# A change to a kernel

A Trainium2 kernel in Tile for eight cores. Each change is traced through the code before it is run; then its result is given, and at the end why.

## The inputs

From the reference program:

~~~python
kernel_name = 'mk_decoder_postln_d1_seqx_r4_f4fd8a'
~~~

The reference program's inputs, by name, type and shape, before any split over the cores:

~~~text
x: bfloat16 [4, 512, 512]
fside_BxS2xS2_0: bfloat16 [4, 512, 512]
ctx_1024: bfloat16 [4, 512, 256]
L0_attn_Wqkv: bfloat16 [512, 1536]
L0_attn_bqkv: bfloat16 [1536]
L0_attn_Wo: bfloat16 [512, 512]
L0_attn_bo: bfloat16 [512]
L0_ffn_gate_w: bfloat16 [16, 512]
L0_ffn_expert_bias: bfloat16 [16]
L0_ffn_w1: bfloat16 [16, 512, 352]
L0_ffn_w2: bfloat16 [16, 352, 512]
L0_ffn_w3: bfloat16 [16, 512, 352]
L0_ffn_sw1: bfloat16 [512, 704]
L0_ffn_sw2: bfloat16 [704, 512]
L0_ffn_sw3: bfloat16 [512, 704]
~~~

## The kernel

This version passes the check below.

~~~python
import numpy as np
import concourse.bass as bass
from concourse import mybir
from concourse.masks import make_identity
BF = mybir.dt.bfloat16
F32 = mybir.dt.float32
F16 = mybir.dt.float16
OP = mybir.AluOpType
AF = mybir.ActivationFunctionType
AX = mybir.AxisListType
MAGIC = 1536.0
EPS_Q = 1e-6
GROUPS = [list(range(8))]
def input_shard_spec():
    b = ("core_a", "core_b")
    return {"x": (b, None, None), "fside_BxS2xS2_0": (b, None, None), "ctx_1024": (b, None, None)}
class K:
    def __init__(self, tc, ins, outs):
        self.tc, self.nc, self.ins, self.out = tc, tc.nc, ins, outs[0]
        self.n = 0
    def ps(self, shape, dt=F32):
        self.n += 1
        return self.psum.tile(shape, dt, tag="ps", name=f"ps{self.n}")
    def t(self, shape, dt, name, bufs=None, tag=None):
        self.n += 1
        kw = {} if bufs is None else {"bufs": bufs}
        return self.pool.tile(shape, dt, name=f"{name}_{self.n}", tag=tag or f"{name}_{self.n}", **kw)
    def copy(self, out, in_, eng):
        if eng == "v":
            self.nc.vector.tensor_copy(out, in_)
        else:
            self.nc.scalar.activation(out, in_, AF.Copy)
    def ag(self, o, i):
        tc = self.tc
        with tc.collective(replica_groups=GROUPS, shared_outs=[o], sems=1) as cc:
            (recv,) = cc.sems
            inc = cc.remote_dma_broadcast_einops(o, i, remote_sem=recv, repeat="R p f -> S p R f")
            cc.wait_inc(recv, 16, acquire=[o])
def kernel(tc, ins, outs):
    nc = tc.nc
    k = K(tc, ins, outs)
    V, S, G, T = nc.vector, nc.scalar, nc.gpsimd, nc.tensor
    out = outs[0]
    hmask = np.zeros((2, 128, 256), np.float32)
    for h in range(2):
        p = np.arange(128)[:, None]
        kk = np.arange(256)[None, :]
        hmask[h] = np.where(kk <= 2 * p + h, 0.0, -30000.0)
    import ml_dtypes
    mask_d = nc.inline_tensor(hmask.astype(ml_dtypes.bfloat16), name="cmask")
    selm = np.zeros((4, 128, 8), np.float32)
    for b in range(4):
        selm[b, :, 2 * b : 2 * b + 2] = 1.0
    sel_d = nc.inline_tensor(selm, name="cselm")
    exq = np.zeros((16, 28, 128), np.float32)
    slot_of = {}
    ns = 0
    chunk_slot = []
    for c in range(44):
        es = sorted({(128 * c + p) // 352 for p in range(128)})
        key = (es[0], (128 * c) % 352 if len(es) > 1 else -1)
        if key not in slot_of:
            slot_of[key] = ns
            for p in range(128):
                exq[(128 * c + p) // 352, ns, p] = 1.0
            ns += 1
        chunk_slot.append(slot_of[key])
    NS = ns
    exp_d = nc.inline_tensor(exq[:, :NS].astype(ml_dtypes.bfloat16), name="cexp")
    pid = nc.sync.partition_id()
    par = pid % 2
    bat = pid // 2
    with tc.sbuf_pool(name="sb", bufs=1) as pool, tc.psum_pool(name="psum", bufs=8) as psum:
        k.pool, k.psum = pool, psum
        t, ps = k.t, k.ps
        xk = t([128, 4, 512], BF, "xk", tag="T4a")
        xo = t([128, 2, 512], BF, "xo")
        nc.sync.dma_start(out=xk[:], in_=ins["x"][0].rearrange("(j p) d -> p j d", p=128))
        nc.sync.dma_start(
            out=xo[:],
            in_=ins["x"].rearrange("b (t p two) d -> (b two) p t d", two=2, p=128)[bass.ds(par, 1)].rearrange("o p t d -> p (o t) d"),
        )
        wqkv = t([128, 4, 1536], BF, "wqkv", tag="T16")
        wq_v = ins["L0_attn_Wqkv"][:].rearrange("(c p) n -> p c n", p=128)
        for c in range(4):
            nc.sync.dma_start(out=wqkv[:, c, :], in_=wq_v[:, c, :])
        b12 = t([12, 128], BF, "b12")
        nc.scalar.dma_start(out=b12[:], in_=ins["L0_attn_bqkv"][:].rearrange("(c p) -> c p", p=128))
        bv = t([1, 512], BF, "bv")
        nc.scalar.dma_start(out=bv[:], in_=ins["L0_attn_bqkv"][1024:1536].rearrange("(o n) -> o n", o=1))
        bo = t([1, 512], BF, "bo")
        nc.scalar.dma_start(out=bo[:], in_=ins["L0_attn_bo"][:].rearrange("(o n) -> o n", o=1))
        maskq = t([128, 256], BF, "maskq")
        nc.sync.dma_start(out=maskq[:], in_=mask_d[bass.ds(par, 1)].rearrange("o p n -> p (o n)"))
        wo = t([128, 4, 512], BF, "wo", tag="T4d")
        nc.sync.dma_start(out=wo[:], in_=ins["L0_attn_Wo"][:].rearrange("(c p) n -> p c n", p=128))
        w1q = t([128, 4, 512], BF, "w1q", tag="w1q")
        nc.sync.dma_start(out=w1q[:], in_=ins["fside_BxS2xS2_0"][0].rearrange("(c p) n -> p c n", p=128))
        w2q = t([128, 4, 256], BF, "w2q")
        nc.sync.dma_start(out=w2q[:], in_=ins["ctx_1024"][0].rearrange("(c p) n -> p c n", p=128))
        selt = t([128, 8], F32, "selt")
        nc.sync.dma_start(out=selt[:], in_=sel_d[bass.ds(bat, 1)].rearrange("o p n -> p (o n)"))
        gw = t([16, 512], BF, "gw")
        nc.scalar.dma_start(out=gw[:], in_=ins["L0_ffn_gate_w"][:])
        eb = t([1, 16], BF, "eb")
        nc.scalar.dma_start(out=eb[:], in_=ins["L0_ffn_expert_bias"][:].rearrange("(o n) -> o n", o=1))
        SW1 = t([128, 4, 704], BF, "SW1")
        SW3 = t([128, 4, 704], BF, "SW3")
        SW2 = t([128, 6, 512], BF, "SW2")
        nc.sync.dma_start(out=SW1[:], in_=ins["L0_ffn_sw1"][:].rearrange("(c p) n -> p c n", p=128))
        nc.sync.dma_start(out=SW3[:], in_=ins["L0_ffn_sw3"][:].rearrange("(c p) n -> p c n", p=128))
        nc.sync.dma_start(out=SW2[:, 0:5, :], in_=ins["L0_ffn_sw2"][0:640, :].rearrange("(c p) n -> p c n", p=128))
        nc.sync.dma_start(out=SW2[0:64, 5, :], in_=ins["L0_ffn_sw2"][640:704, :])
        W1, W3, W2 = [], [], []
        w2v = ins["L0_ffn_w2"][:].rearrange("e i d -> (e i) d").rearrange("(c p) d -> p c d", p=128)
        for g in range(4):
            W1.append(t([128, 4, 1408], BF, "W1", bufs=3, tag="W1"))
            W3.append(t([128, 4, 1408], BF, "W3", bufs=3, tag="W3"))
            W2.append(t([128, 11, 512], BF, "W2", bufs=3, tag="W2"))
            for e in range(4):
                nc.sync.dma_start(out=W1[g][:, :, 352 * e : 352 * (e + 1)], in_=ins["L0_ffn_w1"][4 * g + e].rearrange("(c p) i -> p c i", p=128))
                nc.sync.dma_start(out=W3[g][:, :, 352 * e : 352 * (e + 1)], in_=ins["L0_ffn_w3"][4 * g + e].rearrange("(c p) i -> p c i", p=128))
            nc.sync.dma_start(out=W2[g][:, 0:6, :], in_=w2v[:, 11 * g : 11 * g + 6, :])
            nc.sync.dma_start(out=W2[g][:, 6:11, :], in_=w2v[:, 11 * g + 6 : 11 * g + 11, :])
        idb = t([128, 128], BF, "idb")
        make_identity(nc, idb[:])
        idf = t([128, 128], F32, "idf")
        make_identity(nc, idf[:])
        idh = t([128, 128], F16, "idh")
        make_identity(nc, idh[:])
        onesr = t([1, 128], BF, "onesr")
        V.memset(onesr[:], 1.0)
        onesf = t([128, 128], F32, "onesf")
        V.memset(onesf[:], 1.0)
        mhalf = t([128, 4], F32, "mhalf")
        V.memset(mhalf[:], -0.5)
        phalf = t([128, 4], F32, "phalf")
        V.memset(phalf[:], 0.5)
        magic = t([128, 1], F32, "magic")
        V.memset(magic[:], MAGIC)
        bT = t([128, 12], F32, "bT")
        p_ = ps([128, 12], BF)
        T.transpose(p_[:], b12[:], idb[0:12, 0:12])
        V.tensor_copy(bT[:], p_[:])
        xT = t([128, 4, 512], BF, "xT", tag="T4b")
        xoT = t([128, 4, 256], BF, "xoT", tag="hq1")
        for c in range(4):
            p_ = ps([128, 4, 128], BF)
            for j in range(4):
                T.transpose(p_[:, j, :], xk[:, j, 128 * c : 128 * c + 128], idb[:])
            k.copy(xT[:, c, :], p_[:].rearrange("p j n -> p (j n)"), "v" if c % 2 else "s")
        for c2 in range(2):
            p_ = ps([128, 2, 2, 128], BF)
            for ci in range(2):
                c = 2 * c2 + ci
                for j in range(2):
                    T.transpose(p_[:, ci, j, :], xo[:, j, 128 * c : 128 * c + 128], idb[:])
            k.copy(xoT[:, 2 * c2 : 2 * c2 + 2, :], p_[:].rearrange("p c j n -> p c (j n)"), "v" if c2 else "s")
        qT = t([128, 4, 256], BF, "qT", tag="hq0")
        kT = t([128, 4, 512], BF, "kT", tag="T4c")
        va = t([128, 4, 16, 33], BF, "va", tag="T7")
        V.memset(va[:, :, :, 32:33], 1.0)
        sc_q = 1.0 / float(np.sqrt(32.0))
        for c in range(4):
            p_ = ps([128, 256])
            for d in range(4):
                T.matmul(p_[:], lhsT=wqkv[:, d, 128 * c : 128 * c + 128], rhs=xoT[:, d, :], start=d == 0, stop=d == 3)
            V.tensor_scalar(qT[:, c, :], p_[:], bT[:, c : c + 1], sc_q, OP.add, OP.mult)
            p_ = ps([128, 512])
            for d in range(4):
                T.matmul(p_[:], lhsT=wqkv[:, d, 512 + 128 * c : 512 + 128 * c + 128], rhs=xT[:, d, :], start=d == 0, stop=d == 3)
            S.activation(kT[:, c, :], p_[:], AF.Identity, bias=bT[:, 4 + c : 5 + c])
        for j in range(4):
            p_ = ps([128, 512])
            for d in range(4):
                T.matmul(p_[:], lhsT=xT[:, d, 128 * j : 128 * j + 128], rhs=wqkv[:, d, 1024:1536], start=d == 0, stop=False)
            T.matmul(p_[:], lhsT=onesr[:], rhs=bv[:], start=False, stop=True)
            V.tensor_copy(va[:, j, :, 0:32], p_[:].rearrange("p (h n) -> p h n", h=16))
        ao = t([128, 2, 16, 32], BF, "ao", tag="ao")
        for tt in range(2):
            nk = 256 * (tt + 1)
            nj = nk // 128
            for h in range(16):
                c, r = h // 4, 32 * (h % 4)
                s_ = ps([128, nk])
                T.matmul(s_[:, nk - 256 :], lhsT=idb[:], rhs=maskq[:], start=True, stop=False, skip_group_check=True)
                T.matmul(s_[:], lhsT=qT[r : r + 32, c, 128 * tt : 128 * tt + 128], rhs=kT[r : r + 32, c, 0:nk], start=False, stop=True, skip_group_check=True)
                nm = t([128, 1], F32, "nm", bufs=4, tag="nm")
                V.tensor_reduce(nm[:], s_[:], AX.X, OP.max, negate=True)
                pe = t([128, 512], BF, "pe", bufs=3, tag="pe")
                S.activation(pe[:, 0:nk], s_[:], AF.Exp, bias=nm[:])
                pt_ = ps([128, 4, 128], BF)
                for j in range(nj):
                    T.transpose(pt_[:, j, :], pe[:, 128 * j : 128 * j + 128], idb[:])
                pt = t([128, 4, 128], BF, "pt", bufs=3, tag="pt")
                k.copy(pt[:, 0:nj, :], pt_[:, 0:nj, :], "v" if h % 2 else "s")
                o_ = ps([128, 33])
                for j in range(nj):
                    T.matmul(o_[:], lhsT=pt[:, j, :], rhs=va[:, j, h, :], start=j == 0, stop=j == nj - 1)
                rs = t([128, 1], F32, "rs", bufs=4, tag="rs")
                V.reciprocal(rs[:], o_[:, 32:33])
                V.tensor_scalar(ao[:, tt, h, :], o_[:, 0:32], rs[:], None, OP.mult)
        def layernorm(src_tiles, dst):
            st = t([128, 2, 6], F32, "st")
            mv = t([128, 2, 2], F32, "mv")
            rstd = t([128, 2], F32, "rstd")
            for i in range(2):
                V.bn_stats(st[:, i, :], src_tiles[i])
                V.bn_aggr(mv[:, i, :], st[:, i, :])
            ve = t([128, 2], F32, "ve")
            V.tensor_scalar(ve[:], mv[:, :, 1], 1e-5, None, OP.add)
            G.tensor_tensor(rstd[:], ve[:], mhalf[:, 0:2], OP.pow)
            for i in range(2):
                V.tensor_scalar(dst[:, i, :], src_tiles[i], mv[:, i, 0:1], rstd[:, i : i + 1], OP.subtract, OP.mult)
        aoT = t([128, 4, 256], BF, "aoT", tag="aoT")
        for c2 in range(2):
            p_ = ps([128, 2, 2, 128], BF)
            for ci in range(2):
                for j in range(2):
                    T.transpose(p_[:, ci, j, :], ao[:, j].rearrange("p h n -> p (h n)")[:, 128 * (2 * c2 + ci) : 128 * (2 * c2 + ci) + 128], idb[:])
            k.copy(aoT[:, 2 * c2 : 2 * c2 + 2, :], p_[:].rearrange("p c j n -> p c (j n)"), "v" if c2 else "s")
        x1p = t([128, 2, 512], F32, "x1p", tag="T4a")
        for tt in range(2):
            p_ = ps([128, 512])
            for c in range(4):
                T.matmul(p_[:], lhsT=aoT[:, c, 128 * tt : 128 * tt + 128], rhs=wo[:, c, :], start=c == 0, stop=False)
            T.matmul(p_[:], lhsT=onesr[:], rhs=bo[:], start=False, stop=True)
            V.tensor_tensor(x1p[:, tt, :], p_[:], xo[:, tt, :], OP.add)
        x1 = t([128, 2, 512], F32, "x1")
        layernorm([x1p[:, 0, :], x1p[:, 1, :]], x1)
        def amax_cols(src, n, nd, dt, ident, cols, tagn):
            per = 512 // (128 * n) if dt == F32 else 1024 // (128 * n)
            nch = nd // 128
            for c0 in range(0, nch, per):
                m = min(per, nch - c0)
                p_ = ps([128, m, n, 128], dt)
                for c in range(m):
                    for i in range(n):
                        T.transpose(p_[:, c, i, :], src[i][:, 128 * (c0 + c) : 128 * (c0 + c) + 128], ident[:])
                V.tensor_reduce(cols[:, c0 : c0 + m], p_[:].rearrange("p c i n -> p c (i n)"), AX.X, OP.max, apply_absolute_value=True)
        def w_inv_amax(wq, nd, tagn):
            nc4 = nd // 128
            a = t([128, nc4], F32, f"wam{tagn}")
            amax_cols([wq[:, i, :] for i in range(4)], 4, nd, BF, idb, a[:], f"w{tagn}")
            r = t([128, nc4], F32, f"wri{tagn}")
            V.tensor_scalar(r[:], a[:], EPS_Q, None, OP.max)
            V.reciprocal(r[:], r[:])
            return r
        rw1 = w_inv_amax(w1q, 512, "a")
        rw2 = w_inv_amax(w2q, 256, "b")
        def bcast_row(col, n, tagn):
            p_ = ps([128, n, 128])
            for c in range(n):
                dg = t([128, 128], F32, "dg", bufs=3, tag="dg")
                V.tensor_scalar(dg[:], idf[:], col[:, c : c + 1], None, OP.mult)
                T.matmul(p_[:, c, :], lhsT=onesf[:], rhs=dg[:], start=True, stop=True)
            return p_[:].rearrange("p a b -> p (a b)")
        def smooth_quant(xs_in, wq, rw, nd, tagn):
            nch = nd // 128
            send = t([128, nch], F32, f"send{tagn}")
            amax_cols(xs_in, 2, nd, F32, idf, send[:], f"x{tagn}")
            allm = t([128, 8, nch], F32, f"allm{tagn}")
            k.ag(allm[:], send[:])
            am = t([128, nch, 8], F32, f"amm{tagn}")
            V.tensor_tensor(am[:], allm[:].rearrange("p r c -> p c r"), selt[:].unsqueeze(1).to_broadcast([128, nch, 8]), OP.mult)
            ax = t([128, nch], F32, f"ax{tagn}")
            V.tensor_reduce(ax[:], am[:], AX.X, OP.max)
            raw = t([128, nch], F32, f"raw{tagn}")
            V.scalar_tensor_tensor(raw[:], ax[:], EPS_Q, rw[:], OP.max, OP.mult)
            sv = t([128, nch], F32, f"sv{tagn}")
            G.tensor_tensor(sv[:], raw[:], phalf[:, 0:nch], OP.pow)
            V.tensor_scalar(sv[:], sv[:], EPS_Q, None, OP.max)
            rv = t([128, nch], F32, f"rv{tagn}")
            V.reciprocal(rv[:], sv[:])
            s_row = bcast_row(sv, nch, f"s{tagn}")
            r_row = bcast_row(rv, nch, f"r{tagn}")
            scales = t([128, 6], F32, f"scl{tagn}")
            def quant(src, row, idx):
                y = t([128, nd], F32, "y", bufs=2, tag="y")
                V.tensor_tensor(y[:], src, row, OP.mult)
                mx = t([128, 1], F32, f"mx{tagn}", bufs=3, tag=f"mx{tagn}")
                V.tensor_reduce(mx[:], y[:], AX.X, OP.max, apply_absolute_value=True)
                V.tensor_scalar(scales[:, idx : idx + 1], mx[:], EPS_Q, 1.0 / 127.0, OP.max, OP.mult)
                inv = t([128, 1], F32, f"inv{tagn}", bufs=3, tag=f"inv{tagn}")
                V.reciprocal(inv[:], scales[:, idx : idx + 1])
                q = t([128, nd], F16, "q", bufs=2, tag="q")
                S.activation(q[:], y[:], AF.Identity, bias=magic[:], scale=inv[:])
                return q
            xqT = t([128, nch, 2, 128], BF, f"xqT{tagn}", tag="xqT")
            wqT = t([128, nch, 4, 128], BF, f"wqT{tagn}", tag="wqT")
            def flip(q, dstT, i, eng):
                p_ = ps([128, nch, 128], F16)
                for c in range(nch):
                    T.transpose(p_[:, c, :], q[:, 128 * c : 128 * c + 128], idh[:])
                if eng == "v":
                    V.tensor_scalar(dstT[:, :, i, :], p_[:], -MAGIC, None, OP.add)
                else:
                    S.activation(dstT[:, :, i, :], p_[:], AF.Copy, bias=-MAGIC)
            for i in range(4):
                flip(quant(wq[:, i, :], s_row, 2 + i), wqT, i, "s")
            for i in range(2):
                flip(quant(xs_in[i], r_row, i), xqT, i, "s")
            wrow = bcast_row(scales[:, 2:6], 4, f"w{tagn}")
            wr = t([128, 512], F32, "wr", tag="wr")
            S.activation(wr[:], wrow, AF.Copy)
            hs = []
            for i in range(2):
                p_ = ps([128, 512])
                for c in range(nch):
                    T.matmul(p_[:], lhsT=xqT[:, c, i, :], rhs=wqT[:, c].rearrange("p a b -> p (a b)"), start=c == 0, stop=c == nch - 1)
                h_ = t([128, 512], F32, f"hq{i}", tag=f"hq{i}")
                V.scalar_tensor_tensor(h_[:], p_[:], scales[:, i : i + 1], wr[:], OP.mult, OP.mult)
                hs.append(h_)
            return hs
        h1 = smooth_quant([x1[:, 0, :], x1[:, 1, :]], w1q, rw1, 512, "1")
        a = t([128, 2, 256], F32, "a", tag="aoT")
        for i in range(2):
            sg = t([128, 256], F32, "sg", bufs=2, tag="y")
            S.activation(sg[:], h1[i][:, 0:256], AF.Silu)
            V.tensor_tensor(a[:, i, :], sg[:], h1[i][:, 256:512], OP.mult)
        h2 = smooth_quant([a[:, 0, :], a[:, 1, :]], w2q, rw2, 256, "2")
        x2p = t([128, 2, 512], F32, "x2p", tag="T4b")
        for i in range(2):
            V.tensor_tensor(x2p[:, i, :], h2[i][:], x1[:, i, :], OP.add)
        x2 = t([128, 2, 512], F32, "x2", tag="T4d")
        layernorm([x2p[:, 0, :], x2p[:, 1, :]], x2)
        gwT = t([128, 4, 16], F32, "gwT")
        p_ = ps([128, 4, 16], BF)
        for c in range(4):
            T.transpose(p_[:, c, :], gw[:, 128 * c : 128 * c + 128], idb[0:16, 0:16])
        V.tensor_copy(gwT[:], p_[:])
        ebr = t([128, 16], F32, "ebr")
        p_ = ps([128, 16])
        T.matmul(p_[:], lhsT=onesr[:], rhs=eb[:], start=True, stop=True)
        V.tensor_copy(ebr[:], p_[:])
        x2Tf = t([128, 4, 256], F32, "x2Tf", tag="T4c")
        x2T = t([128, 4, 256], BF, "x2T", tag="w1q")
        for c2 in range(2):
            p_ = ps([128, 2, 2, 128])
            for ci in range(2):
                c = 2 * c2 + ci
                for j in range(2):
                    T.transpose(p_[:, ci, j, :], x2[:, j, 128 * c : 128 * c + 128], idf[:])
            S.activation(x2T[:, 2 * c2 : 2 * c2 + 2, :], p_[:].rearrange("p c j n -> p c (j n)"), AF.Copy)
            V.tensor_copy(x2Tf[:, 2 * c2 : 2 * c2 + 2, :], p_[:].rearrange("p c j n -> p c (j n)"))
        lg = ps([128, 2, 16])
        for j in range(2):
            for c in range(4):
                T.matmul(lg[:, j, :], lhsT=x2Tf[:, c, 128 * j : 128 * j + 128], rhs=gwT[:, c, :], start=c == 0, stop=c == 3)
        sc = t([128, 2, 16], F32, "sc")
        S.activation(sc[:], lg[:], AF.Sigmoid)
        scb = t([128, 2, 16], F32, "scb")
        V.tensor_tensor(scb[:], sc[:], ebr[:].unsqueeze(1).to_broadcast([128, 2, 16]), OP.add)
        gm = t([128, 2, 8], F32, "gm")
        V.memset(gm[:], -1e30)
        V.tensor_reduce(gm[:, :, 0:4], scb[:].rearrange("p t (g e) -> p t g e", g=4), AX.X, OP.max)
        top = t([128, 2, 8], F32, "top")
        gsel = t([128, 2, 4], F32, "gsel")
        msk = t([128, 2, 16], F32, "msk")
        sel = t([128, 2, 16], F32, "sel")
        top4 = t([128, 2, 8], F32, "top4")
        for j in range(2):
            V.max(top[:, j, :], gm[:, j, :])
            V.tensor_scalar(gsel[:, j, :], gm[:, j, 0:4], top[:, j, 1:2], 1.0, OP.is_ge, OP.subtract)
        V.scalar_tensor_tensor(
            msk[:].rearrange("p t (g e) -> p (t g) e", g=4),
            gsel[:].rearrange("p t g -> p (t g)").unsqueeze(2).to_broadcast([128, 8, 4]),
            1e30,
            scb[:].rearrange("p t (g e) -> p (t g) e", g=4),
            OP.mult,
            OP.add,
        )
        wsum = t([128, 2], F32, "wsum")
        cw = t([128, 2, 16], F32, "cw")
        for j in range(2):
            V.max(top4[:, j, :], msk[:, j, :])
            V.scalar_tensor_tensor(sel[:, j, :], msk[:, j, :], top4[:, j, 3:4], sc[:, j, :], OP.is_ge, OP.mult)
        V.tensor_reduce(wsum[:], sel[:], AX.X, OP.add)
        V.reciprocal(wsum[:], wsum[:])
        V.tensor_tensor(cw[:], sel[:], wsum[:].unsqueeze(2).to_broadcast([128, 2, 16]), OP.mult)
        cwT = t([16, 256], BF, "cwT")
        p_ = ps([16, 2, 128])
        for j in range(2):
            T.transpose(p_[:, j, :], cw[:, j, :], idf[:])
        V.tensor_copy(cwT[:], p_[:].rearrange("p j n -> p (j n)"))
        exm = t([16, NS, 128], BF, "exm", tag="T7")
        nc.gpsimd.dma_start(out=exm[:], in_=exp_d[:])
        cwB = t([128, NS, 256], BF, "cwB", tag="T16")
        yps = [psum.tile([128, 512], F32, tag="yacc", name=f"yacc{i}", bufs=2) for i in range(2)] if False else [ps([128, 512]) for _ in range(2)]
        def up(w1, w3, lo, n, cwslot):
            p_ = ps([128, 2, 256])
            for m, w in ((0, w1), (1, w3)):
                for d in range(4):
                    T.matmul(p_[0:n, m, :], lhsT=w[:, d, lo : lo + n], rhs=x2T[:, d, :], start=d == 0, stop=d == 3)
            sg = t([128, 256], BF, "sgc", bufs=3, tag="dg")
            S.activation(sg[0:n], p_[0:n, 0, :], AF.Silu)
            h_ = t([128, 256], BF, "hc", bufs=3, tag="pe")
            V.tensor_tensor(h_[0:n], p_[0:n, 1, :], sg[0:n], OP.mult)
            if cwslot is None:
                return h_
            h2_ = t([128, 256], BF, "hw", bufs=3, tag="pt")
            V.tensor_tensor(h2_[:], h_[:], cwB[:, cwslot, :], OP.mult)
            return h2_
        def down(h_, n, w, first, last):
            for j in range(2):
                T.matmul(yps[j][:], lhsT=h_[0:n, 128 * j : 128 * j + 128], rhs=w, start=first, stop=last)
        def bc(s):
            n = min(2, NS - s)
            p_ = ps([128, 2, 256])
            for i in range(n):
                T.matmul(p_[:, i, :], lhsT=exm[:, s + i, :], rhs=cwT[:], start=True, stop=True)
            S.activation(cwB[:, s : s + n, :], p_[:, 0:n, :], AF.Copy)
        work = [("s", c) for c in range(6)] + [("e", c) for c in range(44)]
        prev = None
        for idx, (kind, c) in enumerate(work):
            if kind == "s":
                n = 128 if c < 5 else 64
                cur = (up(SW1, SW3, 128 * c, n, None), n, SW2[0:n, c, :])
            else:
                if c == 0:
                    for s in range(0, NS, 2):
                        bc(s)
                cur = (up(W1[c // 11], W3[c // 11], 128 * (c % 11), 128, chunk_slot[c]), 128, W2[c // 11][:, c % 11, :])
            if prev is not None:
                down(*prev, idx == 1, False)
            prev = cur
        down(*prev, False, True)
        yo = t([128, 2, 512], F32, "yo", tag="T4a")
        for j in range(2):
            V.tensor_tensor(yo[:, j, :], yps[j][:], x2[:, j, :], OP.add)
        xf = t([128, 2, 512], BF, "xf", tag="ao")
        layernorm([yo[:, 0, :], yo[:, 1, :]], xf)
        ya = t([128, 8, 1024], BF, "ya", tag="T16")
        k.ag(ya[:], xf[:].rearrange("p t d -> p (t d)"))
        ov = out.rearrange("b (t p two) d -> b two p t d", two=2, p=128)
        for r in range(8):
            [nc.sync, nc.scalar][r % 2].dma_start(out=ov[r // 2][r % 2], in_=ya[:, r, :].rearrange("p (t d) -> p t d", t=2))
~~~

## The check

Each version is built for the chip and then run in the instruction-level simulator with its race detector on. The run must end, and the outputs must be finite and agree with the reference within bounds. A version can fail by a data race, a semaphore race, a deadlock, NaN or inf, wrong values, a read of memory that it has not written, or a refusal by the build. The simulator fills memory that was never written with NaN and refuses most reads of bytes that still belong to an earlier tile. Tile gives a tile its slot at its first write; tiles of one tag take their slots in the order in which the code first writes them, while other ready work may be reordered; a deadlock over slots is found when the kernel is built.

## Change 1, to the kernel above

~~~diff
--- before.py
+++ after.py
@@ -18,9 +18,10 @@
     def __init__(self, tc, ins, outs):
         self.tc, self.nc, self.ins, self.out = tc, tc.nc, ins, outs[0]
         self.n = 0
-    def ps(self, shape, dt=F32):
+    def ps(self, shape, dt=F32, tag="ps", bufs=None):
         self.n += 1
-        return self.psum.tile(shape, dt, tag="ps", name=f"ps{self.n}")
+        kw = {} if bufs is None else {"bufs": bufs}
+        return self.psum.tile(shape, dt, tag=tag, name=f"ps{self.n}", **kw)
     def t(self, shape, dt, name, bufs=None, tag=None):
         self.n += 1
         kw = {} if bufs is None else {"bufs": bufs}
@@ -41,13 +42,17 @@
     k = K(tc, ins, outs)
     V, S, G, T = nc.vector, nc.scalar, nc.gpsimd, nc.tensor
     out = outs[0]
-    hmask = np.zeros((2, 128, 256), np.float32)
+    import ml_dtypes
+    pp = np.arange(128)[:, None]
+    ii = np.arange(128)[None, :]
+    hm01 = np.zeros((2, 128, 2, 128), np.float32)
+    hmneg = np.zeros((2, 128, 2, 128), np.float32)
     for h in range(2):
-        p = np.arange(128)[:, None]
-        kk = np.arange(256)[None, :]
-        hmask[h] = np.where(kk <= 2 * p + h, 0.0, -30000.0)
-    import ml_dtypes
-    mask_d = nc.inline_tensor(hmask.astype(ml_dtypes.bfloat16), name="cmask")
+        own, oth = pp <= ii, pp <= ii + h - 1
+        hm01[h] = np.stack([own, oth], 1)
+        hmneg[h] = np.where(np.stack([own.T, oth.T], 1), 0.0, -30000.0)
+    hm = np.stack([hm01, hmneg], 1).astype(ml_dtypes.bfloat16)
+    mask_d = nc.inline_tensor(hm, name="cmask")
     selm = np.zeros((4, 128, 8), np.float32)
     for b in range(4):
         selm[b, :, 2 * b : 2 * b + 2] = 1.0
@@ -70,28 +75,29 @@
     pid = nc.sync.partition_id()
     par = pid % 2
     bat = pid // 2
-    with tc.sbuf_pool(name="sb", bufs=1) as pool, tc.psum_pool(name="psum", bufs=8) as psum:
-        k.pool, k.psum = pool, psum
+    with tc.sbuf_pool(name="sb", bufs=1) as pool:
+        k.pool = pool
+        psA = tc.psum_pool(name="psA", bufs=2)
+        k.psum = psA.__enter__()
+        ps2 = lambda shape, dt=F32: k.ps(shape, dt, "s2", 3)
         t, ps = k.t, k.ps
-        xk = t([128, 4, 512], BF, "xk", tag="T4a")
-        xo = t([128, 2, 512], BF, "xo")
-        nc.sync.dma_start(out=xk[:], in_=ins["x"][0].rearrange("(j p) d -> p j d", p=128))
-        nc.sync.dma_start(
-            out=xo[:],
-            in_=ins["x"].rearrange("b (t p two) d -> (b two) p t d", two=2, p=128)[bass.ds(par, 1)].rearrange("o p t d -> p (o t) d"),
-        )
+        xk = t([128, 4, 512], BF, "xk", tag="xk")
+        xv = ins["x"].rearrange("b (t p two) d -> (b two) p t d", two=2, p=128)
+        nc.sync.dma_start(out=xk[:, 0:2, :], in_=xv[bass.ds(par, 1)].rearrange("o p t d -> p (o t) d"))
+        nc.sync.dma_start(out=xk[:, 2:4, :], in_=xv[bass.ds(1 - par, 1)].rearrange("o p t d -> p (o t) d"))
+        xo = xk[:, 0:2, :]
         wqkv = t([128, 4, 1536], BF, "wqkv", tag="T16")
         wq_v = ins["L0_attn_Wqkv"][:].rearrange("(c p) n -> p c n", p=128)
-        for c in range(4):
-            nc.sync.dma_start(out=wqkv[:, c, :], in_=wq_v[:, c, :])
+        for c in range(3):
+            nc.sync.dma_start(out=wqkv[:, :, 512 * c : 512 * c + 512], in_=wq_v[:, :, 512 * c : 512 * c + 512])
         b12 = t([12, 128], BF, "b12")
         nc.scalar.dma_start(out=b12[:], in_=ins["L0_attn_bqkv"][:].rearrange("(c p) -> c p", p=128))
         bv = t([1, 512], BF, "bv")
         nc.scalar.dma_start(out=bv[:], in_=ins["L0_attn_bqkv"][1024:1536].rearrange("(o n) -> o n", o=1))
         bo = t([1, 512], BF, "bo")
         nc.scalar.dma_start(out=bo[:], in_=ins["L0_attn_bo"][:].rearrange("(o n) -> o n", o=1))
-        maskq = t([128, 256], BF, "maskq")
-        nc.sync.dma_start(out=maskq[:], in_=mask_d[bass.ds(par, 1)].rearrange("o p n -> p (o n)"))
+        mask = t([128, 2, 2, 128], BF, "mask")
+        nc.sync.dma_start(out=mask[:], in_=mask_d[bass.ds(par, 1)].rearrange("o m p a n -> p (o m) a n"))
         wo = t([128, 4, 512], BF, "wo", tag="T4d")
         nc.sync.dma_start(out=wo[:], in_=ins["L0_attn_Wo"][:].rearrange("(c p) n -> p c n", p=128))
         w1q = t([128, 4, 512], BF, "w1q", tag="w1q")
@@ -143,63 +149,137 @@
         T.transpose(p_[:], b12[:], idb[0:12, 0:12])
         V.tensor_copy(bT[:], p_[:])
         xT = t([128, 4, 512], BF, "xT", tag="T4b")
-        xoT = t([128, 4, 256], BF, "xoT", tag="hq1")
-        for c in range(4):
-            p_ = ps([128, 4, 128], BF)
-            for j in range(4):
-                T.transpose(p_[:, j, :], xk[:, j, 128 * c : 128 * c + 128], idb[:])
-            k.copy(xT[:, c, :], p_[:].rearrange("p j n -> p (j n)"), "v" if c % 2 else "s")
-        for c2 in range(2):
-            p_ = ps([128, 2, 2, 128], BF)
-            for ci in range(2):
-                c = 2 * c2 + ci
-                for j in range(2):
-                    T.transpose(p_[:, ci, j, :], xo[:, j, 128 * c : 128 * c + 128], idb[:])
-            k.copy(xoT[:, 2 * c2 : 2 * c2 + 2, :], p_[:].rearrange("p c j n -> p c (j n)"), "v" if c2 else "s")
+        for jj in range(2):
+            for c2 in range(2):
+                p_ = ps([128, 2, 2, 128], BF)
+                for ci in range(2):
+                    for j in range(2):
+                        c = 2 * c2 + ci
+                        T.transpose(p_[:, ci, j, :], xk[:, 2 * jj + j, 128 * c : 128 * c + 128], idb[:])
+                k.copy(xT[:, 2 * c2 : 2 * c2 + 2, 256 * jj : 256 * jj + 256], p_[:].rearrange("p c j n -> p c (j n)"), "v" if c2 else "s")
         qT = t([128, 4, 256], BF, "qT", tag="hq0")
         kT = t([128, 4, 512], BF, "kT", tag="T4c")
         va = t([128, 4, 16, 33], BF, "va", tag="T7")
         V.memset(va[:, :, :, 32:33], 1.0)
         sc_q = 1.0 / float(np.sqrt(32.0))
-        for c in range(4):
-            p_ = ps([128, 256])
+        def qk_proj(c):
+            p_ = ps2([128, 2, 512])
             for d in range(4):
-                T.matmul(p_[:], lhsT=wqkv[:, d, 128 * c : 128 * c + 128], rhs=xoT[:, d, :], start=d == 0, stop=d == 3)
-            V.tensor_scalar(qT[:, c, :], p_[:], bT[:, c : c + 1], sc_q, OP.add, OP.mult)
-            p_ = ps([128, 512])
+                T.matmul(p_[:, 0, 0:256], lhsT=wqkv[:, d, 128 * c : 128 * c + 128], rhs=xT[:, d, 0:256], start=d == 0, stop=d == 3)
+            V.tensor_scalar(qT[:, c, :], p_[:, 0, 0:256], bT[:, c : c + 1], sc_q, OP.add, OP.mult)
             for d in range(4):
-                T.matmul(p_[:], lhsT=wqkv[:, d, 512 + 128 * c : 512 + 128 * c + 128], rhs=xT[:, d, :], start=d == 0, stop=d == 3)
-            S.activation(kT[:, c, :], p_[:], AF.Identity, bias=bT[:, 4 + c : 5 + c])
-        for j in range(4):
+                T.matmul(p_[:, 1, :], lhsT=wqkv[:, d, 512 + 128 * c : 512 + 128 * c + 128], rhs=xT[:, d, :], start=d == 0, stop=d == 3)
+            if c % 2:
+                V.tensor_scalar(kT[:, c, :], p_[:, 1, :], bT[:, 4 + c : 5 + c], None, OP.add)
+            else:
+                S.activation(kT[:, c, :], p_[:, 1, :], AF.Identity, bias=bT[:, 4 + c : 5 + c])
+        def v_proj(j):
             p_ = ps([128, 512])
             for d in range(4):
                 T.matmul(p_[:], lhsT=xT[:, d, 128 * j : 128 * j + 128], rhs=wqkv[:, d, 1024:1536], start=d == 0, stop=False)
             T.matmul(p_[:], lhsT=onesr[:], rhs=bv[:], start=False, stop=True)
             V.tensor_copy(va[:, j, :, 0:32], p_[:].rearrange("p (h n) -> p h n", h=16))
         ao = t([128, 2, 16, 32], BF, "ao", tag="ao")
-        for tt in range(2):
-            nk = 256 * (tt + 1)
-            nj = nk // 128
-            for h in range(16):
-                c, r = h // 4, 32 * (h % 4)
-                s_ = ps([128, nk])
-                T.matmul(s_[:, nk - 256 :], lhsT=idb[:], rhs=maskq[:], start=True, stop=False, skip_group_check=True)
-                T.matmul(s_[:], lhsT=qT[r : r + 32, c, 128 * tt : 128 * tt + 128], rhs=kT[r : r + 32, c, 0:nk], start=False, stop=True, skip_group_check=True)
-                nm = t([128, 1], F32, "nm", bufs=4, tag="nm")
-                V.tensor_reduce(nm[:], s_[:], AX.X, OP.max, negate=True)
-                pe = t([128, 512], BF, "pe", bufs=3, tag="pe")
-                S.activation(pe[:, 0:nk], s_[:], AF.Exp, bias=nm[:])
-                pt_ = ps([128, 4, 128], BF)
-                for j in range(nj):
-                    T.transpose(pt_[:, j, :], pe[:, 128 * j : 128 * j + 128], idb[:])
-                pt = t([128, 4, 128], BF, "pt", bufs=3, tag="pt")
-                k.copy(pt[:, 0:nj, :], pt_[:, 0:nj, :], "v" if h % 2 else "s")
-                o_ = ps([128, 33])
-                for j in range(nj):
-                    T.matmul(o_[:], lhsT=pt[:, j, :], rhs=va[:, j, h, :], start=j == 0, stop=j == nj - 1)
-                rs = t([128, 1], F32, "rs", bufs=4, tag="rs")
-                V.reciprocal(rs[:], o_[:, 32:33])
-                V.tensor_scalar(ao[:, tt, h, :], o_[:, 0:32], rs[:], None, OP.mult)
+        rl = t([128, 2, 16], F32, "rl")
+        m01 = mask[:, 0]
+        pts = {}
+        def scores(c, cc):
+            for rp in range(2):
+                s_ = ps2([128, 2, 512])
+                for ri in range(2):
+                    r = 32 * (2 * rp + ri)
+                    for a in range(2):
+                        T.matmul(s_[:, ri, 256 * a : 256 * a + 256], lhsT=kT[r : r + 32, c, 256 * a : 256 * a + 128], rhs=qT[r : r + 32, c, :], start=True, stop=True)
+                pt = t([128, 2, 2, 2, 128], BF, "pt1", bufs=4, tag="pt1")
+                S.activation(pt[:].rearrange("p r a b n -> p r (a b n)"), s_[:], AF.Exp)
+                V.tensor_tensor(pt[:, :, :, 0, :], pt[:, :, :, 0, :], m01.unsqueeze(1).to_broadcast([128, 2, 2, 128]), OP.mult)
+                pts[(c, rp)] = pt
+        def late(cp):
+            for rp in range(2):
+                s_ = ps2([128, 2, 2, 2, 128])
+                for ri in range(2):
+                    r = 32 * (2 * rp + ri)
+                    for ci in range(2):
+                        for a in range(2):
+                            c = 2 * cp + ci
+                            T.matmul(s_[:, ri, ci, a, :], lhsT=kT[r : r + 32, c, 256 * a + 128 : 256 * a + 256], rhs=qT[r : r + 32, c, 128:256], start=True, stop=True)
+                pt = t([128, 2, 2, 2, 128], BF, "pt2", bufs=3, tag="pt2")
+                S.activation(pt[:].rearrange("p r c a n -> p (r c a n)"), s_[:].rearrange("p r c a n -> p (r c a n)"), AF.Exp)
+                v = pt[:].rearrange("p r c a n -> p (r c) a n")
+                V.tensor_tensor(v, v, m01.unsqueeze(1).to_broadcast([128, 4, 2, 128]), OP.mult)
+                pts[("l", cp, rp)] = pt
+        def av(cp):
+            for tt in range(2):
+                o_ = ps([128, 8, 33])
+                for hh in range(8):
+                    ci, rr = hh // 4, hh % 4
+                    h = 8 * cp + hh
+                    p1, p2 = pts[(2 * cp + ci, rr // 2)], pts[("l", cp, rr // 2)]
+                    blocks = [(p1[:, rr % 2, a, tt, :], va[:, 2 * a, h, :]) for a in range(2)]
+                    if tt:
+                        blocks += [(p2[:, rr % 2, ci, a, :], va[:, 2 * a + 1, h, :]) for a in range(2)]
+                    for i, (l_, r_) in enumerate(blocks):
+                        T.matmul(o_[:, hh, :], lhsT=l_, rhs=r_, start=i == 0, stop=i == len(blocks) - 1)
+                rv_ = rl[:, tt, 8 * cp : 8 * cp + 8]
+                V.reciprocal(rv_, o_[:, :, 32])
+                V.tensor_tensor(ao[:, tt, 8 * cp : 8 * cp + 8, :], o_[:, :, 0:32], rv_.unsqueeze(2).to_broadcast([128, 8, 32]), OP.mult)
+        qk_proj(0)
+        scores(0, 0)
+        qk_proj(1)
+        scores(1, 0)
+        late(0)
+        qk_proj(2)
+        for j in range(4):
+            v_proj(j)
+        scores(2, 1)
+        av(0)
+        qk_proj(3)
+        scores(3, 1)
+        late(1)
+        av(1)
+        ok = t([128, 32], F32, "ok")
+        okc = t([128, 1], F32, "okc")
+        rlf = rl[:].rearrange("p a h -> p (a h)")
+        V.tensor_scalar(ok[:], rlf, 1e20, None, OP.is_lt)
+        V.scalar_tensor_tensor(ok[:], rlf, 1e-30, ok[:], OP.is_gt, OP.mult)
+        V.tensor_reduce(okc[:], ok[:], AX.X, OP.add)
+        def attention_true_max():
+            for tt in range(2):
+                nj = 2 * (tt + 1)
+                for h in range(16):
+                    c, r = h // 4, 32 * (h % 4)
+                    s_ = ps([128, nj, 128])
+                    n = 0
+                    for jb in range(tt + 1):
+                        for a in range(2):
+                            T.matmul(s_[:, n, :], lhsT=qT[r : r + 32, c, 128 * tt : 128 * tt + 128], rhs=kT[r : r + 32, c, 256 * a + 128 * jb : 256 * a + 128 * jb + 128], start=True, stop=True)
+                            n += 1
+                    sm = t([128, 4, 128], F32, "sm", bufs=1, tag="sm")
+                    if tt:
+                        V.tensor_copy(sm[:, 0:2, :], s_[:, 0:2, :])
+                    V.tensor_tensor(sm[:, nj - 2 : nj, :], s_[:, nj - 2 : nj, :], mask[:, 1], OP.add)
+                    nm = t([128, 1], F32, "nm", bufs=2, tag="nm")
+                    V.tensor_reduce(nm[:], sm[:, 0:nj, :], AX.XY, OP.max, negate=True)
+                    pe = t([128, 4, 128], BF, "pe", bufs=1, tag="pe1")
+                    S.activation(pe[:, 0:nj, :], sm[:, 0:nj, :], AF.Exp, bias=nm[:])
+                    pt_ = ps([128, 4, 128], BF)
+                    for j in range(nj):
+                        T.transpose(pt_[:, j, :], pe[:, j, :], idb[:])
+                    pt = t([128, 4, 128], BF, "ptf", bufs=1, tag="pt1f")
+                    V.tensor_copy(pt[:, 0:nj, :], pt_[:, 0:nj, :])
+                    o_ = ps([128, 33])
+                    for j in range(nj):
+                        T.matmul(o_[:], lhsT=pt[:, j, :], rhs=va[:, 2 * (j % 2) + j // 2, h, :], start=j == 0, stop=j == nj - 1)
+                    rs = t([128, 1], F32, "rs", bufs=2, tag="rs")
+                    V.reciprocal(rs[:], o_[:, 32:33])
+                    V.tensor_scalar(ao[:, tt, h, :], o_[:, 0:32], rs[:], None, OP.mult)
+        psA.__exit__(None, None, None)
+        psB = tc.psum_pool(name="psB", bufs=8)
+        k.psum = psB.__enter__()
+        okp = ps([1, 1])
+        T.matmul(okp[:], lhsT=okc[:], rhs=onesf[:, 0:1], start=True, stop=True)
+        flag = t([1, 1], mybir.dt.int32, "flag")
+        V.tensor_scalar(flag[:], okp[:], 4095.5, None, OP.is_lt)
         def layernorm(src_tiles, dst):
             st = t([128, 2, 6], F32, "st")
             mv = t([128, 2, 2], F32, "mv")
@@ -213,21 +293,9 @@
             for i in range(2):
                 V.tensor_scalar(dst[:, i, :], src_tiles[i], mv[:, i, 0:1], rstd[:, i : i + 1], OP.subtract, OP.mult)
         aoT = t([128, 4, 256], BF, "aoT", tag="aoT")
-        for c2 in range(2):
-            p_ = ps([128, 2, 2, 128], BF)
-            for ci in range(2):
-                for j in range(2):
-                    T.transpose(p_[:, ci, j, :], ao[:, j].rearrange("p h n -> p (h n)")[:, 128 * (2 * c2 + ci) : 128 * (2 * c2 + ci) + 128], idb[:])
-            k.copy(aoT[:, 2 * c2 : 2 * c2 + 2, :], p_[:].rearrange("p c j n -> p c (j n)"), "v" if c2 else "s")
         x1p = t([128, 2, 512], F32, "x1p", tag="T4a")
-        for tt in range(2):
-            p_ = ps([128, 512])
-            for c in range(4):
-                T.matmul(p_[:], lhsT=aoT[:, c, 128 * tt : 128 * tt + 128], rhs=wo[:, c, :], start=c == 0, stop=False)
-            T.matmul(p_[:], lhsT=onesr[:], rhs=bo[:], start=False, stop=True)
-            V.tensor_tensor(x1p[:, tt, :], p_[:], xo[:, tt, :], OP.add)
         x1 = t([128, 2, 512], F32, "x1")
-        layernorm([x1p[:, 0, :], x1p[:, 1, :]], x1)
+        send1 = t([128, 4], F32, "send1")
         def amax_cols(src, n, nd, dt, ident, cols, tagn):
             per = 512 // (128 * n) if dt == F32 else 1024 // (128 * n)
             nch = nd // 128
@@ -246,8 +314,28 @@
             V.tensor_scalar(r[:], a[:], EPS_Q, None, OP.max)
             V.reciprocal(r[:], r[:])
             return r
+        def post_attn():
+            for c2 in range(2):
+                p_ = ps([128, 2, 2, 128], BF)
+                for ci in range(2):
+                    for j in range(2):
+                        T.transpose(p_[:, ci, j, :], ao[:, j].rearrange("p h n -> p (h n)")[:, 128 * (2 * c2 + ci) : 128 * (2 * c2 + ci) + 128], idb[:])
+                k.copy(aoT[:, 2 * c2 : 2 * c2 + 2, :], p_[:].rearrange("p c j n -> p c (j n)"), "v" if c2 else "s")
+            for tt in range(2):
+                p_ = ps([128, 512])
+                for c in range(4):
+                    T.matmul(p_[:], lhsT=aoT[:, c, 128 * tt : 128 * tt + 128], rhs=wo[:, c, :], start=c == 0, stop=False)
+                T.matmul(p_[:], lhsT=onesr[:], rhs=bo[:], start=False, stop=True)
+                V.tensor_tensor(x1p[:, tt, :], p_[:], xo[:, tt, :], OP.add)
+            layernorm([x1p[:, 0, :], x1p[:, 1, :]], x1)
+            amax_cols([x1[:, 0, :], x1[:, 1, :]], 2, 512, F32, idf, send1[:], "x1")
         rw1 = w_inv_amax(w1q, 512, "a")
         rw2 = w_inv_amax(w2q, 256, "b")
+        post_attn()
+        bad = nc.values_load(flag[0:1, 0:1], engines=[mybir.EngineType.PE, mybir.EngineType.DVE, mybir.EngineType.Activation, mybir.EngineType.Pool, mybir.EngineType.SP], min_val=0, max_val=1)
+        with tc.If(bad > 0):
+            attention_true_max()
+            post_attn()
         def bcast_row(col, n, tagn):
             p_ = ps([128, n, 128])
             for c in range(n):
@@ -255,10 +343,11 @@
                 V.tensor_scalar(dg[:], idf[:], col[:, c : c + 1], None, OP.mult)
                 T.matmul(p_[:, c, :], lhsT=onesf[:], rhs=dg[:], start=True, stop=True)
             return p_[:].rearrange("p a b -> p (a b)")
-        def smooth_quant(xs_in, wq, rw, nd, tagn):
+        def smooth_quant(xs_in, wq, rw, nd, tagn, send=None):
             nch = nd // 128
-            send = t([128, nch], F32, f"send{tagn}")
-            amax_cols(xs_in, 2, nd, F32, idf, send[:], f"x{tagn}")
+            if send is None:
+                send = t([128, nch], F32, f"send{tagn}")
+                amax_cols(xs_in, 2, nd, F32, idf, send[:], f"x{tagn}")
             allm = t([128, 8, nch], F32, f"allm{tagn}")
             k.ag(allm[:], send[:])
             am = t([128, nch, 8], F32, f"amm{tagn}")
@@ -312,7 +401,7 @@
                 V.scalar_tensor_tensor(h_[:], p_[:], scales[:, i : i + 1], wr[:], OP.mult, OP.mult)
                 hs.append(h_)
             return hs
-        h1 = smooth_quant([x1[:, 0, :], x1[:, 1, :]], w1q, rw1, 512, "1")
+        h1 = smooth_quant([x1[:, 0, :], x1[:, 1, :]], w1q, rw1, 512, "1", send1)
         a = t([128, 2, 256], F32, "a", tag="aoT")
         for i in range(2):
             sg = t([128, 256], F32, "sg", bufs=2, tag="y")
@@ -386,7 +475,7 @@
         exm = t([16, NS, 128], BF, "exm", tag="T7")
         nc.gpsimd.dma_start(out=exm[:], in_=exp_d[:])
         cwB = t([128, NS, 256], BF, "cwB", tag="T16")
-        yps = [psum.tile([128, 512], F32, tag="yacc", name=f"yacc{i}", bufs=2) for i in range(2)] if False else [ps([128, 512]) for _ in range(2)]
+        yps = [ps([128, 512]) for _ in range(2)]
         def up(w1, w3, lo, n, cwslot):
             p_ = ps([128, 2, 256])
             for m, w in ((0, w1), (1, w3)):
@@ -435,3 +524,4 @@
         ov = out.rearrange("b (t p two) d -> b two p t d", two=2, p=128)
         for r in range(8):
             [nc.sync, nc.scalar][r % 2].dma_start(out=ov[r // 2][r % 2], in_=ya[:, r, :].rearrange("p (t d) -> p t d", t=2))
+        psB.__exit__(None, None, None)
~~~

### Trace

1. The diff, hunk by hunk.
 - `ps` gains `tag` and `bufs`.
 - `mask_d` becomes [2,2,128,2,128], holding a 0/1 mask and a -30000 mask.
 - The PSUM pool splits into `psA` (tag `ps` with 2 slots, `s2` with 3) and later `psB` (8 slots).
 - `xk` gets its own tag and holds own-parity tokens, then other-parity tokens. `xo` becomes a view of it.
 - `wqkv` loads by column thirds. `maskq` becomes `mask`.
 - `xoT` goes away. Projections become functions.
 - Attention is transposed, without a maximum: `scores`, `late`, `av`, tags `pt1` (4 bufs) and `pt2` (3).
 - `ok`, `okc`, `flag` and `attention_true_max` (tags `sm`, `pe1`, `pt1f`) are added.
 - `post_attn` runs once plainly and once inside `tc.If(bad > 0)`.
 - `send1` is passed to the first `smooth_quant`. The pools are closed by hand.

2. PSUM space. Does `psA` fit? An `s2` tile such as `[128, 2, 512]` in F32 is 4096 bytes, so two banks. Three slots are six banks, and `ps` adds two one-bank slots. That makes eight banks, exactly the bank count. `psB` opens after `psA.__exit__`, and `k.ps` reads `self.psum` at each call, so the later tiles go to `psB`.

3. Banks in `scores`. For rp=0, ri=0 has r=0 and writes bank 0 of `s_`; ri=1 has r=32 and writes bank 1. The Trainium skill's PSUM page says two row tiles must not write one bank at once. Here the row tile changes together with the bank. In `late`, one `ri` spans 2*2*128 = 512 words, again one bank per row tile. Each output there is one complete `start=True, stop=True` matmul, so clearing the bits destroys no open sum.

4. `av`: `o_` is [128,8,33], 1056 bytes, one bank. The eight groups are issued one after another, each finishing before the next starts. At hh=0, tt=0 there are two blocks; at hh=7, tt=1 there are four. A later start clears bits, not the data of a finished group.

5. Token order. For own keys, 2p+par <= 2i+par gives p <= i. For the other parity, par=0 gives p <= i-1 and par=1 gives p <= i. The line `own, oth = pp <= ii, pp <= ii + h - 1` matches. `scores` takes key columns `256 * a : 256 * a + 128`, and `av` takes `va[:, 2 * a, h, :]`, the same block. `late` takes the second block, matched by `2 * a + 1`. Query block 1 needs no mask against key block 0, and only index 0 is masked.

6. Slots of `pt1`. `scores(0, 0)` and `scores(1, 0)` fill all four. `scores(2, 1)` writes its fifth tile before `av(0)` appears in the code, and only `av(0)` frees the first. Is that a cycle? `av(0)` needs tiles 0 to 3, `late(0)` and `v_proj`, none of which needs tile 5. Its matmuls are ready work that may be scheduled ahead of the blocked Exp. `scores(2, 1)` holds at most two `s2` slots meanwhile, while `av(0)` uses `ps`. So there is no cycle. `pt2` takes two tiles from `late(0)`, then one free slot and one freed by `av(0)`.

7. Flag path. `rl` has 32 values per partition, all written by four `av` halves. The total is 128*32 = 4096, and `4095.5` gives 0 when all are good. `flag` is written before `values_load`. `qT`, `kT` and `va` stay live to the conditional; their tags are next written afterwards, by `hq0`, `x2Tf` and `exm`. `send1` is written by `post_attn` before its gather.

8. Operands. The Exp reads two PSUM banks in one instruction, which the Trainium skill's advanced-details page allows on trn2. VectorE's masked products are in SBUF, and other VectorE operations have only one PSUM tensor. `1 - par` needs reversed subtraction on an expression; the printed lines do not show whether that is supported.

9. SBUF growth. `pt1` is 2048 bytes times 4 = 8192, `pt2` 2048 times 3 = 6144, and `sm`, `pe1`, `pt1f` take 2048+1024+1024. `xk` no longer shares `T4a`, so 4096 more, less 2048 for `xo`. `mask` adds 512. The old `pe` and `pt` tags shrink from 3072 to 1536 each, because only `hc` and `hw` remain. Net growth is 17920 bytes, so a total is due.

10. Large tags in bytes per partition: W1, W3, W2 at 3*11264 each = 101376. `T4a`, `xk`, `T4b`, `T4c`, `T4d`, `w1q`, `x1` at 4096 each = 28672, making 130048. `T16` 16384 (from `ya`): 146432. `SW1`, `SW3`, `SW2` 17408: 163840. `T7`: NS is 7 per eleven chunks, so 28, and `exm` is 7168: 171008. `w2q`, `ao`, `aoT`, `hq0`, `hq1` 10240: 181248. `pt1` and `pt2` 14336: 195584. Fallback tiles 4096: 199680. `y` 4096, `q` 2048, `xqT` 2048, `wqT` 4096, `wr` 2048: 214016. `dg` 1536, `pe` 1536, `pt` 1536: 218624. Identities and ones 1792, `gw`, `bv`, `bo`, `b12` 3328, `mask` 1024: 224768. The small tiles, padded to 32 bytes, come to about 4320, so about 229088.

11. The limit. The Trainium skill's SBUF page gives 224 KiB active and about 208 KiB usable after the descriptor scratch, 212992 bytes. The version before the change comes to roughly 210.7 thousand bytes, which is below that. The new sum exceeds 212992 by about 16 thousand bytes, before any of the small tiles count. Against the full 229376 it would fit by a few hundred bytes only, so the verdict turns on the reserved scratch. No tag in the sum can be dropped: one pool `sb` holds them all to the end.

12. Weighing. Banks, mask, slots and the flag path close. The space total does not close under the stated usable size, and a full pool is met at build time, before anything runs. The chief doubt is whether this build reserves the 16 KiB; a lesser one is `1 - par`. The forecast is a refusal by the build for lack of SBUF space.

Verdict before the run: the build refuses it (chance of passing: 40 in 100).

### Result

The version was refused by the build.

~~~text
ValueError: Not enough space for pool "sb" with 223.71875 kb per partition, max_allocated=0 in MemoryType.SB. There was 207.8740234375 kb per partition left
Pool allocated at kernel.py:93
~~~

## Trying a fix

Step 11 found this: its total of 229088 bytes is the message's 223.71875 kb for pool "sb", against 207.8740234375 kb left. A repair must free 16225 bytes; tiles written after attention can take slots of dead attention tiles, keeping the new algorithm whole.

~~~diff
--- before.py
+++ after.py
@@ -366,5 +366,5 @@
             scales = t([128, 6], F32, f"scl{tagn}")
             def quant(src, row, idx):
-                y = t([128, nd], F32, "y", bufs=2, tag="y")
+                y = t([128, nd], F32, "y", bufs=4, tag="pt1")
                 V.tensor_tensor(y[:], src, row, OP.mult)
                 mx = t([128, 1], F32, f"mx{tagn}", bufs=3, tag=f"mx{tagn}")
@@ -373,9 +373,9 @@
                 inv = t([128, 1], F32, f"inv{tagn}", bufs=3, tag=f"inv{tagn}")
                 V.reciprocal(inv[:], scales[:, idx : idx + 1])
-                q = t([128, nd], F16, "q", bufs=2, tag="q")
+                q = t([128, nd], F16, "q", bufs=3, tag="pt2")
                 S.activation(q[:], y[:], AF.Identity, bias=magic[:], scale=inv[:])
                 return q
-            xqT = t([128, nch, 2, 128], BF, f"xqT{tagn}", tag="xqT")
-            wqT = t([128, nch, 4, 128], BF, f"wqT{tagn}", tag="wqT")
+            xqT = t([128, nch, 2, 128], BF, f"xqT{tagn}", tag="xk")
+            wqT = t([128, nch, 4, 128], BF, f"wqT{tagn}", tag="T4b")
             def flip(q, dstT, i, eng):
                 p_ = ps([128, nch, 128], F16)
@@ -391,5 +391,5 @@
                 flip(quant(xs_in[i], r_row, i), xqT, i, "s")
             wrow = bcast_row(scales[:, 2:6], 4, f"w{tagn}")
-            wr = t([128, 512], F32, "wr", tag="wr")
+            wr = t([128, 512], F32, "wr", tag="T16")
             S.activation(wr[:], wrow, AF.Copy)
             hs = []
@@ -405,5 +405,5 @@
         a = t([128, 2, 256], F32, "a", tag="aoT")
         for i in range(2):
-            sg = t([128, 256], F32, "sg", bufs=2, tag="y")
+            sg = t([128, 256], F32, "sg", bufs=4, tag="pt1")
             S.activation(sg[:], h1[i][:, 0:256], AF.Silu)
             V.tensor_tensor(a[:, i, :], sg[:], h1[i][:, 256:512], OP.mult)
@@ -484,9 +484,9 @@
             sg = t([128, 256], BF, "sgc", bufs=3, tag="dg")
             S.activation(sg[0:n], p_[0:n, 0, :], AF.Silu)
-            h_ = t([128, 256], BF, "hc", bufs=3, tag="pe")
+            h_ = t([128, 256], BF, "hc", bufs=4, tag="pt1")
             V.tensor_tensor(h_[0:n], p_[0:n, 1, :], sg[0:n], OP.mult)
             if cwslot is None:
                 return h_
-            h2_ = t([128, 256], BF, "hw", bufs=3, tag="pt")
+            h2_ = t([128, 256], BF, "hw", bufs=3, tag="pt2")
             V.tensor_tensor(h2_[:], h_[:], cwB[:, cwslot, :], OP.mult)
             return h2_
~~~

The tags `y`, `q`, `xqT`, `wqT`, `wr`, `pe` and `pt` vanish, 17408 bytes in all, leaving 211680 of about 212863. No host slot grows. Each host's earlier tile has its last use before the new first write: `xT` and `wqkv` after the projections, `xk` after the conditional, `wqT` before `x2p`. The slot chains therefore close without a cycle. The remaining risk is a fault in the conditional or the attention values that the space refusal hid. Chance of passing: 77 in 100.

The patched version passed the check.

The run confirms that the request now fits and the program passes; the patched version was not run on a chip. The patch cures the shortage for the check and keeps the attention change whole. It gives up separate slots: the tiles of seven former tags, declared on eight changed lines, now wait for earlier tiles. By count, with the other tags as they are, keeping any one of the seven separate would overrun the limit again, since the smallest is 1536 bytes and 1183 are left; no run tested one alone. The total of 229088 that the fix credits to step 11 stands in step 10; step 11 compares it with the limit. Whether the run entered `attention_true_max` is not shown.

## Why change 1 failed

The message gives the rule: the summed slots of pool `sb` must fit what the build leaves per partition. `sb` is opened once with `bufs=1`, so every distinct tag holds its space throughout, whether or not its tiles' lifetimes overlap. What protected the lines before was only room: the earlier kernel took 210816 bytes, 2047 below the limit of 212863, and the change added about nine times that.

On a chip. The build refuses this version, so no program exists and nothing reaches a chip.

The trace in hindsight. Steps 10 and 11 decided it; step 10's "about 229088" was exact. Step 11 is false in "before any of the small tiles count": 229088 already includes the 4320; without them the excess over 212992 is 11776. Step 9's "Net growth is 17920" leaves out `rl`, `ok`, `okc` and `flag`, less the halved `nm` and `rs`: 192 more at 32-byte padding. It also leaves out the `st`, `mv`, `rstd` and `ve` of one more `layernorm` call, since `post_attn` is called twice and `t` gives each call new tags: 160 more, 352 in all. The true limit is 129 below step 11's 212992. The doubt over the reserved scratch is settled. `1 - par` stands in the patched version, which settles step 8's doubt.

To carry over. When a change adds or enlarges tags in a pool that lives for the whole kernel, sum all tags per partition, each as its largest tile, padded to 32 bytes, times `bufs`. Compare the sum with what the build leaves, here 212863 bytes, just under 208 KiB, rather than with the active 224 KiB.
